# A change to a kernel

A Trainium2 kernel in Tile. Each change is traced through the code before it is run; then its result is given, and at the end why.

## The inputs

From the reference program:

~~~python
kernel_name = 'mk_perceiver_d1_seqx_r2_a373e8'
~~~

The reference program's inputs, by name, type and shape:

~~~text
x: float32 [8, 64, 512]
ctx_1024: float32 [8, 1601, 512]
mask_BxS2_if0: int32 [8, 1601]
L0_xattn_Wk: float32 [512, 512]
L0_xattn_bk: float32 [512]
L0_xattn_Wv: float32 [512, 512]
L0_xattn_bv: float32 [512]
L0_xattn_Wq: float32 [512, 512]
L0_xattn_bq: float32 [512]
L0_xattn_Woff: float32 [80, 512]
L0_xattn_boff: float32 [80]
L0_xattn_Wo: float32 [512, 512]
L0_xattn_bo: float32 [512]
L0_attn_log_A: float32 [512]
L0_attn_W_B: float32 [512, 512]
L0_attn_b_B: float32 [512]
L0_attn_W_C: float32 [512, 512]
L0_attn_b_C: float32 [512]
L0_attn_W_D: float32 [512, 512]
L0_attn_b_D: float32 [512]
L0_attn_log_dt: float32 [1]
L0_ffn_router_weight: float32 [16, 512]
L0_ffn_router_bias: float32 [16]
L0_ffn_w_gate: float32 [16, 256, 512]
L0_ffn_w_up: float32 [16, 256, 512]
L0_ffn_w_down: float32 [16, 512, 256]
~~~

## The kernel

This version passes the check below. Parts that the changes do not touch are left out, as marked.

~~~python
import math
from contextlib import ExitStack
import ml_dtypes
import numpy as np
import concourse.bass as bass
import concourse.bacc as bacc
import concourse.tile as tile
from concourse import mybir
from concourse.bass_utils import run_bass_kernel_spmd
from concourse.masks import make_identity
from concourse._compat import with_exitstack
F32 = mybir.dt.float32
F32R = mybir.dt.float32r
BF16 = mybir.dt.bfloat16
F16 = mybir.dt.float16
I32 = mybir.dt.int32
U32 = mybir.dt.uint32
AF = mybir.ActivationFunctionType
ALU = mybir.AluOpType
AX = mybir.AxisListType
PSUM = bass.MemoryType.PSUM
P = 128
B, Q, D = 8, 64, 512
T = B * Q
H, HD, NK = 16, 32, 5
S = 1601
NC = D // P
NT = T // P
HT = T // 2
E, I = 16, 256
LO_POS, HI_POS = 96, 1569
NQ = NK * Q
BLOCKS = [3, 3, 3, 2, 2, 2] + [1] * 4 + [0] * 6
ORDER = [0, 6, 1, 7, 2, 8, 3, 9, 4, 5]
UNITS = [r for r in ORDER for _ in range(BLOCKS[r])]
NU = len(UNITS)
FEW = [10, 11, 12, 13]
CAP = 32
NM = NU + len(FEW)
NOVER = 15
MAGIC = 12582912.0
NBLK = 13
class Work:
    def __init__(self, nc):
        self.nc = nc
    def split(self, hi, lo, src, lo_eng=None, hi_eng=None):
        nc = self.nc
        if hi_eng is None:
            nc.scalar.copy(hi, src)
        else:
            hi_eng.tensor_copy(hi, src)
        return (lo_eng or nc.vector).tensor_tensor(lo, src, hi, ALU.subtract)
    def mm3(self, out, lh, rh, steps, more_follow=False):
        n = len(steps)
        for i, k in enumerate(steps):
            lhi, llo = lh(k)
            rhi, rlo = rh(k)
            last = i == n - 1 and not more_follow
            self.nc.tensor.matmul(out, lhi, rlo, start=(i == 0), stop=False)
            self.nc.tensor.matmul(out, lhi, rhi, start=False, stop=False)
            self.nc.tensor.matmul(out, llo, rhi, start=False, stop=last)
def layernorms(nc, pool, xs, outs, tag, centred=None):
    V = nc.vector
    n = len(xs)
    mv = pool.tile([P, n, 2], F32, name=f"bmv{tag}", tag=f"bmv{n}")
    for i, x in enumerate(xs):
        st = pool.tile([P, 6], F32, name=f"bst{tag}{i}", tag="bst")
        V.bn_stats(st, x)
        V.bn_aggr(mv[:, i], st)
    if centred:
        for i, x in enumerate(xs):
            V.tensor_scalar(outs[i], x, mv[:, i, 0:1], None, ALU.subtract)
            centred(i, outs[i])
    ve = pool.tile([P, n], F32, name=f"ve{tag}", tag=f"ve{n}")
    V.tensor_scalar(ve, mv[:, :, 1], 1e-5, None, ALU.add)
    xh = pool.tile([P, n], F32, name=f"xh{tag}", tag=f"xh{n}")
    V.tensor_scalar(xh, ve, -0.5, None, ALU.mult)
    sh = pool.tile([P, n], I32, name=f"sh{tag}", tag=f"sh{n}")
    V.tensor_scalar(sh, ve.bitcast(I32), 1, None, ALU.arith_shift_right)
    y = pool.tile([P, n], F32, name=f"y{tag}", tag=f"y{n}")
    V.tensor_scalar(y.bitcast(I32), sh, -1.0, 1597463007.0, ALU.mult, ALU.add)
    t = pool.tile([P, n], F32, name=f"t{tag}", tag=f"t{n}")
    for _ in range(3):
        if n == 1:
            V.scalar_tensor_tensor(t, y, y, xh, ALU.mult, ALU.mult)
        else:
            V.tensor_tensor(t, y, y, ALU.mult)
            V.tensor_tensor(t, t, xh, ALU.mult)
        V.scalar_tensor_tensor(y, t, 1.5, y, ALU.add, ALU.mult)
    if not centred:
        for i, x in enumerate(xs):
            V.tensor_scalar(outs[i], x, mv[:, i, 0:1], y[:, i:i + 1], ALU.subtract, ALU.mult)
    return y
@with_exitstack
def tile_perceiver(ctx: ExitStack, tc: tile.TileContext, a, out, dbg=None):
    nc = tc.nc
    wk = Work(nc)
    dbg = dbg or {}
    V = nc.vector
    const = ctx.enter_context(tc.tile_pool(name="const", bufs=1))
    ident = const.tile([P, P], F32, name="ident")
    make_identity(nc, ident)
    x1 = const.tile([P, NT, D], F32, name="x1")
    xv = a["x"].rearrange("(t p) d -> p t d", p=P)
    cones = const.tile([P, 120], F32, name="cones")
    V.memset(cones, 1.0)
    farflag = const.tile([1, 1], I32, name="farflag")
    small = ctx.enter_context(tc.tile_pool(name="small", bufs=4))
    dram = ctx.enter_context(tc.tile_pool(name="dram", bufs=1, space=bass.MemoryType.DRAM))
    xn2d = dram.tile([T, D], F32, name="xn2d")
    ixd = dram.tile([NT, 80, P], F32, name="ixd")
    pools = {}
    def psum(stack, w, n):
        if w:
            pools["w"] = stack.enter_context(tc.tile_pool(name="psW", bufs=w, space=PSUM))
        pools["n"] = stack.enter_context(tc.tile_pool(name="psN", bufs=n, space=PSUM))
    def wide(nm):
        return pools["w"].tile([P, 1024], F32, name=nm, tag="w")
    def narrow(nm):
        return pools["n"].tile([P, 512], F32, name=nm, tag="n")
    def after(first, second):
        tc.add_manual_dep(second.ins, first.ins.name, mybir.DependencyInfo(
            mybir.DependencyClass.NoSync, mybir.DependencyReason.DATA), reason="order")
    def transposed(xn, hi, lo, tt, nm):
        ps = narrow(f"tr{nm}")
        for c in range(NC):
            nc.tensor.transpose(ps[:, c * P:(c + 1) * P], xn[:, c * P:(c + 1) * P], ident)
        v = ps.rearrange("p (c t) -> p c t", c=NC)
        wk.split(hi[:, :, tt * P:(tt + 1) * P], lo[:, :, tt * P:(tt + 1) * P], v)
    def route_constants():
        c = {}
        for nm, sh, dtp in (("rbR", [P, E], F32), ("c_iota", [P, P], F32), ("c_tri", [P, 2, P], BF16),
                            ("c_jlt", [P, 4, 4], F32), ("c_ndg", [P, 4, 4], F32), ("c_tok", [P, NT], F32),
                            ("c_idx", [P, P], F16), ("c_shift", [CAP, 4, P], BF16), ("c_few", [E, P], BF16),
                            ("c_rev", [1, E], BF16), ("c_c16", [P, P], BF16), ("c_rk", [E, 2, P], BF16),
                            ("c_ecol", [E, 1], BF16)):
            c[nm] = rt.tile(sh, dtp, name=nm)
            nc.sync.dma_start(c[nm], a[nm])
        return c
    rt = ctx.enter_context(tc.tile_pool(name="rt", bufs=1))
    pools["r"] = rt
    lg = rt.tile([P, NT, E], F32, name="lg")
    NK4 = NT * 4
    def r_(shape, nm, dtp=F32):
        return pools["r"].tile([P] + shape, dtp, name=nm, tag=nm)
    def route_half(h, rs):
        if h == 0:
            rs.update(sc=r_([NT, E], "scs"), ch=r_([NT, 4, 4], "ch"), oh=r_([NT, 4, E], "oh"),
                      msk=r_([NT, E], "msk", BF16), jblk=r_([NT, E], "jblk"), rank=r_([NT, E], "rank"),
                      posk=r_([NT, 4], "posk"), R=r_([NK4, P], "R", F16))
# ... lines 151 to 153 left out
        def f_(shape, nm, dtp=F32):
            return rt.tile([P] + shape, dtp, name=f"{nm}{h}", tag=f"{nm}{h}")
# ... lines 156 to 186 left out
        V.tensor_tensor(oh[:, n2].rearrange("p t k e -> p (t k) e"), iot[:, None, 0:E].to_broadcast(sh),
                        idf.rearrange("p t k -> p (t k)")[:, :, None].to_broadcast(sh), ALU.is_equal)
        with nc.allow_low_precision(reason="sums of four numbers 0 or 1 with at most one 1"):
            V.tensor_reduce(msk[:, n2], oh[:, n2].rearrange("p t k e -> p t e k"), axis=AX.X, op=ALU.add)
        pr = narrow(f"rank{h}")
        for t in range(2 * h, 2 * h + 2):
            o_ = pr[:, (t % 2) * E:(t % 2 + 1) * E]
            nc.tensor.matmul(o_, tri[:, 0], msk[:, t], start=True, stop=(t == 0))
            for s_ in range(t):
                nc.tensor.matmul(o_, tri[:, 1], msk[:, s_], start=False, stop=(s_ == t - 1))
        rs[f"pr{h}"] = pr
    def route_places(h, rs):
        oh, jblk, rank, posk, R = (rs[k] for k in ("oh", "jblk", "rank", "posk", "R"))
# ... lines 200 to 204 left out
        tmp = rt.tile([P, 2, 4, E], F32, name=f"tmp{h}", tag=f"tmp{h}")
# ... lines 206 to 211 left out
    def route_order(rs):
# ... lines 213 to 221 left out
        key = rt.tile([E, E + 1], F32, name="key", tag="key")
        V.tensor_copy(key, pk[:E, :E + 1])
        GT = rt.tile([E, E], BF16, name="GT", tag="GT")
# ... lines 225 to 228 left out
        OT = rt.tile([E, E], BF16, name="OT", tag="OT")
        V.tensor_scalar(OT, po[:E, :E], rs["c_tok"][:E, 0:1], -1.0, ALU.subtract, ALU.is_equal)
        OF = rt.tile([E, E], BF16, name="OF", tag="OF")
        V.scalar_tensor_tensor(OF, key[:, :E], 16.0 * (CAP + 1), OT, ALU.is_lt, ALU.mult)
        rc = rt.tile([E, 1], F32, name="rc", tag="rc")
        V.tensor_copy(rc, po[:E, E:E + 1])
        Oc = rt.tile([E, E], BF16, name="Oc", tag="Oc")
# ... lines 236 to 241 left out
        eri = rt.tile([1, E], I32, name="eri", tag="eri")
        V.tensor_copy(eri, pb[0:1, 2 * E:3 * E])
        blk = r_([E], "blk")
        V.tensor_scalar(blk, pk[:, :E], 1.0 / 2048.0, 0.49245, ALU.mult, ALU.add)
        V.tensor_scalar(blk, blk, MAGIC, -MAGIC, ALU.add, ALU.add)
        rs.update(pb=pb, eri=eri, blk=blk)
    def chosen(rs, un, n, nm):
        tmp = r_([NT, 4, E], "tmp")
        unk = r_([NK4], "unk")
        V.tensor_tensor(tmp, rs["oh"], un[:, :, None, :].to_broadcast([P, NT, 4, E]), ALU.mult)
        V.tensor_reduce(unk, tmp.rearrange("p t k e -> p (t k) e"), axis=AX.X, op=ALU.add)
        UO = r_([NK4, n], f"UO{nm}", F16)
        sh = [P, NK4, n]
        V.tensor_tensor(UO, rs["c_idx"][:, None, 1:n + 1].to_broadcast(sh), unk[:, :, None].to_broadcast(sh),
                        ALU.is_equal)
        return UO
    def slot_tokens(rs, UO, n):
        pt = narrow("slots")
        for i in range(NK4):
            nc.tensor.matmul(pt[:, :n], rs["R"][:, i], UO[:, i], start=(i == 0), stop=(i == NK4 - 1))
        return pt
    def slot_weights(rs, UO, n, nm):
        sh = [P, NK4, n]
        VW = r_([NK4, 3, n], f"VW{nm}", BF16)
        for i in range(3):
            V.tensor_tensor(VW[:, :, i], UO, rs["wp"][:, i, :, None].to_broadcast(sh), ALU.mult)
        pw = narrow(f"slotw{nm}")
        for i in range(NK4):
            nc.tensor.matmul(pw[:, :3 * n], rs["R1"][:, i], VW[:, i].rearrange("p v u -> p (v u)"),
                             start=(i == 0), stop=(i == NK4 - 1))
        s3 = r_([3, n], f"s3{nm}")
        V.tensor_copy(s3.rearrange("p v u -> p (v u)"), pw[:, :3 * n])
        return s3
    def summed(s3, sw):
        V.tensor_tensor(sw, s3[:, 0], s3[:, 1], ALU.add)
        V.tensor_tensor(sw, sw, s3[:, 2], ALU.add)
    def scatter_places(tok, sidx, emp):
        V.tensor_scalar(emp, tok, 0.5, 4096.0, ALU.is_lt, ALU.mult)
        return V.scalar_tensor_tensor(sidx, tok, -1.0, emp, ALU.add, ALU.add)
    def route_units(rs):
        pb, jblk = rs["pb"], rs["jblk"]
# ... lines 283 to 289 left out
        UO = chosen(rs, un, NM, "m")
        pt = slot_tokens(rs, UO, NM)
        gidx = r_([NU + 1], "gidx", I32)
        last = V.tensor_scalar(gidx[:, :NU], pt[:, :NU], -1.0, 0.0, ALU.add, ALU.max)
        tok = r_([NM], "tok")
        after(last, V.tensor_copy(tok, pt[:, :NM]))
        rs.update(gidx=gidx, UO=UO, tok=tok, tb=tb, last=last)
    def route_weights(rs):
        oh, sc, UO, R, tok, gidx = (rs[k] for k in ("oh", "sc", "UO", "R", "tok", "gidx"))
        sidx = r_([NU + 1], "sidx", I32)
        emp = r_([NU + 1], "emp")
        scatter_places(tok[:, :NU], sidx[:, :NU], emp[:, :NU])
        R1 = r_([NK4, P], "R1", BF16)
        after(rs["last"], V.tensor_scalar(R1, R, 1.0, None, ALU.min))
        tmp = r_([NT, 4, E], "tmpw")
        after(rs["last"], V.tensor_tensor(tmp, oh, sc[:, :, None, :].to_broadcast([P, NT, 4, E]), ALU.mult))
        wts = r_([NT, 4], "wts")
        wtf = wts.rearrange("p t k -> p (t k)")
        V.tensor_reduce(wtf, tmp.rearrange("p t k e -> p (t k) e"), axis=AX.X, op=ALU.add)
        wsum = r_([NT], "wsum")
        V.tensor_reduce(wsum, wts, axis=AX.X, op=ALU.add)
        V.tensor_scalar(wsum, wsum, 1e-20, None, ALU.add)
        V.reciprocal(wsum, wsum)
        V.tensor_tensor(wts, wts, wsum[:, :, None].to_broadcast([P, NT, 4]), ALU.mult)
        V.tensor_scalar(wts, wts, 2.5, None, ALU.mult)
        wp = r_([3, NK4], "wp", BF16)
        w1 = r_([NK4], "w1")
        V.tensor_copy(wp[:, 0], wtf)
        V.tensor_tensor(w1, wtf, wp[:, 0], ALU.subtract)
        V.tensor_copy(wp[:, 1], w1)
        V.tensor_tensor(wp[:, 2], w1, wp[:, 1], ALU.subtract)
        rs.update(wp=wp, R1=R1)
        s3 = slot_weights(rs, UO, NM, "m")
        sw = r_([NU + 1], "sw")
        summed(s3[:, :, :NU], sw[:, :NU])
        nf = len(FEW)
        few = rt.tile([CAP, 5, nf], BF16, name="few", tag="few")
        hund = rt.tile([CAP, nf], F32, name="hund", tag="hund")
        tf = tok[:CAP, NU:NM]
        V.tensor_scalar(hund, tf, 1.0 / 16.0, -0.46875, ALU.mult, ALU.add)
        V.tensor_scalar(hund, hund, MAGIC, -MAGIC, ALU.add, ALU.add)
        V.tensor_scalar(few[:, 0], hund, 16.0, None, ALU.mult)
        V.scalar_tensor_tensor(few[:, 1], hund, -16.0, tf, ALU.mult, ALU.add)
        V.tensor_copy(few[:, 2:], s3[:CAP, :, NU:NM])
        pf = narrow("few")
        for g in range(nf):
            nc.tensor.matmul(pf[:, :5], rs["c_shift"][:, g], few[:, :, g], start=(g == 0), stop=(g == nf - 1))
        f5 = r_([5], "f5")
        V.tensor_copy(f5, pf[:, :5])
        tfew = r_([1], "tfew")
        V.tensor_tensor(tfew, f5[:, 0:1], f5[:, 1:2], ALU.add)
        V.tensor_scalar(gidx[:, NU:], tfew, -1.0, 0.0, ALU.add, ALU.max)
        scatter_places(tfew, sidx[:, NU:], emp[:, NU:])
        summed(f5[:, 2:, None], sw[:, NU:])
        over = r_([E], "over")
        V.tensor_tensor(over, rs["blk"], rs["tb"][:, 0], ALU.subtract)
        V.tensor_scalar(over, over, 0.0, None, ALU.max)
        oend = r_([E], "oend")
        V.tensor_tensor_scan(oend, rs["c_tri"][:, 1, :E], over, 0.0, ALU.mult, ALU.add)
        nov = rt.tile([1, 1], I32, name="nov", tag="nov")
        V.tensor_copy(nov, oend[0:1, E - 1:E])
        rs.update(sw=sw, sidx=sidx, over=over, oend=oend, nov=nov)
    def route_beyond(rs):
        jblk, tb, over, oend, iot = (rs[k] for k in ("jblk", "tb", "over", "oend", "c_iota"))
        ob = r_([E], "ob")
        V.tensor_tensor(ob, oend, over, ALU.subtract)
        V.scalar_tensor_tensor(ob, ob, 1.0, tb[:, 0], ALU.add, ALU.subtract)
        un, inm = r_([NT, E], "un"), r_([NT, E], "inm")
        shE = [P, NT, E]
        V.tensor_tensor(inm, jblk, tb[:, 0, None, :].to_broadcast(shE), ALU.is_ge)
        V.tensor_tensor(un, jblk, ob[:, None, :].to_broadcast(shE), ALU.add)
        V.tensor_tensor(un, un, inm, ALU.mult)
        UO = chosen(rs, un, NOVER, "o")
        tok = r_([NOVER], "toko")
        V.tensor_copy(tok, slot_tokens(rs, UO, NOVER)[:, :NOVER])
        gidx, sidx, emp, sw = (r_([NOVER], f"{n}o", d) for n, d in (("gidx", I32), ("sidx", I32), ("emp", F32),
                                                                    ("sw", F32)))
        V.tensor_scalar(gidx, tok, -1.0, 0.0, ALU.add, ALU.max)
        scatter_places(tok, sidx, emp)
        summed(slot_weights(rs, UO, NOVER, "o"), sw)
        ex1 = r_([NOVER, E], "ex1")
        V.tensor_tensor(ex1, oend[:, None, :].to_broadcast([P, NOVER, E]),
                        iot[:, 0:NOVER, None].to_broadcast([P, NOVER, E]), ALU.is_le)
        exf = r_([NOVER], "exf")
        V.tensor_reduce(exf, ex1, axis=AX.X, op=ALU.add)
        exi = r_([NOVER], "exi", I32)
        V.tensor_scalar(exi, exf, 15.0, None, ALU.min)
        return gidx, sidx, sw, exi
    def layers(general, rs):
        xs = ExitStack()
        psum(xs, 3, 2)
        xp = xs.enter_context(tc.tile_pool(name="xp", bufs=1))
        w8 = xs.enter_context(tc.tile_pool(name="w8", bufs=1))
        rawp = xs.enter_context(tc.tile_pool(name="rawp", bufs=2))
        def load_split(nm, shape, pool, tag=None, lo_engs=(nc.gpsimd,)):
            raw = rawp.tile(shape, F32, name=f"{nm}r", tag="raw")
            hi = pool.tile(shape, F32R, name=f"{nm}h", tag=(tag or nm) + "h")
            lo = pool.tile(shape, F32R, name=f"{nm}l", tag=(tag or nm) + "l")
            n = shape[1] // len(lo_engs)
            for i, eng in enumerate(lo_engs):
                cs = slice(i * n, (i + 1) * n)
                nc.sync.dma_start(raw[:, cs], a[nm][:, cs])
            for i, eng in enumerate(lo_engs):
                cs = slice(i * n, (i + 1) * n)
                wk.split(hi[:, cs], lo[:, cs], raw[:, cs], lo_eng=eng)
            return hi, lo
        def load(nm, shape, pool, dtp=F32):
            t_ = pool.tile(shape, dtp, name=nm)
            nc.sync.dma_start(t_, a[nm])
            return t_
        ap_ = xs.enter_context(tc.tile_pool(name="ap", bufs=2 if general else 3))
        qT = xp.tile([P, NC, T], F32, name="qT")
        flags = xp.tile([80, 2], F32, name="flags")
        kv = {}
        al = ExitStack()
        kvp = al.enter_context(tc.tile_pool(name="kvp", bufs=2 if general else 4))
        crp = al.enter_context(tc.tile_pool(name="crp", bufs=2))
        def load_ctx(b, src=None):
            cr = crp.tile([P, NC, P], F32, name=f"cr{b}", tag="cr")
            nc.sync.dma_start(cr, a["ctxw"][b] if src is None else src)
            return cr
        def project_kv(b, src=None):
            cr = load_ctx(b, src)
            ch = crp.tile([P, NC, P], F32R, name=f"ch{b}", tag="ch")
            cl = crp.tile([P, NC, P], F32R, name=f"cl{b}", tag="cl")
            wk.split(ch, cl, cr, lo_eng=nc.gpsimd)
            kv[b] = kvp.tile([P, 2, D], F32, name=f"kv{b}", tag="kv")
            for j, (wh, wl) in enumerate((wkk, wvv)):
                ps = narrow(f"kvp{b}{j}")
                wk.mm3(ps, lambda c: (ch[:, c, :], cl[:, c, :]),
                       lambda c: (wh[:, c, :], wl[:, c, :]), range(NC))
                V.tensor_tensor(kv[b][:, j], ps, bkv[:, j], ALU.add)
        with ExitStack() as es:
            ep = es.enter_context(tc.tile_pool(name="ep", bufs=1))
            ip = es.enter_context(tc.tile_pool(name="ip", bufs=2))
# ... lines 425 to 427 left out
            for t in range(2, 4):
                nc.sync.dma_start(x1[:, t, :], xv[:, t, :])
            bq = load("bqT", [P, NC], ep)
            woff = load_split("WoffT", [P, NC, 80], ep, None, (V,))
            wkk = load_split("WkT", [P, NC, D], w8, "wa", (nc.gpsimd, nc.gpsimd))
            boff = load("boff", [80, 2], ep)
            mk = load("maskT", [P, 13, B], ep, I32)
            loc = load("c_loc", [80, Q], ep)
            wvv = load_split("WvT", [P, NC, D], w8, "wb", (nc.gpsimd, nc.gpsimd))
            npos = load("c_npos", [P, 1], xp)
            bkv = load("bkv", [P, 2, D], xp)
            Lf = ep.tile([80, B, Q], F32, name="Lf")
            Lif = ep.tile([80, B, Q], F32, name="Lif")
            def two_parts(nm):
                t_ = ap_.tile([P, 2, NC, HT], F32R, name=f"{nm}hl", tag="A")
                return t_[:, 0], t_[:, 1]
            def lengths():
                mf = ep.tile([P, 13, B], F32, name="mf")
                V.tensor_scalar(mf, mk, -1.0, 1.0, ALU.mult, ALU.add)
                ml = ep.tile([P, B], F32, name="ml")
# ... lines 448 to 450 left out
                L = ep.tile([80, B], F32, name="L")
                V.tensor_scalar(L, lps[:80, :B], -1.0, None, ALU.add)
                V.tensor_copy(Lf, L[:, :, None].to_broadcast([80, B, Q]))
                Li = ep.tile([80, B], F32, name="Li")
                V.reciprocal(Li, L)
                V.tensor_copy(Lif, Li[:, :, None].to_broadcast([80, B, Q]))
            for h in range(2):
                xnh, xnl = two_parts(f"xn{h}")
                xn = [ip.tile([P, D], F32, name=f"xn{2 * h + tt}", tag=f"xn{tt}", bufs=1) for tt in range(2)]
# ... lines 460 to 462 left out
                if h == 0:
                    lengths()
                hs = slice(h * HT, (h + 1) * HT)
                qTh, qTl = two_parts(f"qT{h}")
                for e2 in range(2):
                    ps = narrow(f"qps{h}{e2}")
                    for ee in range(2):
                        e = 2 * e2 + ee
                        wk.mm3(ps[:, ee * HT:(ee + 1) * HT],
                               lambda c: (wq[0][:, c, e * P:(e + 1) * P],
                                          wq[1][:, c, e * P:(e + 1) * P]),
                               lambda c: (xnh[:, c, :], xnl[:, c, :]), range(NC))
                        nc.scalar.activation(qT[:, e, hs], ps[:, ee * HT:(ee + 1) * HT],
                                             AF.Identity, bias=bq[:, e:e + 1])
                    wk.split(qTh[:, 2 * e2:2 * e2 + 2, :], qTl[:, 2 * e2:2 * e2 + 2, :],
                             qT[:, 2 * e2:2 * e2 + 2, hs])
                po = narrow(f"po{h}")
                wk.mm3(po[:80, :HT], lambda c: (woff[0][:, c], woff[1][:, c]),
                       lambda c: (qTh[:, c, :], qTl[:, c, :]), range(NC))
                raw = ip.tile([80, HT], F32, name=f"ix{h}", tag="ix")
                V.tensor_scalar(raw, po[:80, :HT], boff[:, 0:1], boff[:, 1:2], ALU.add, ALU.add)
# ... lines 484 to 487 left out
                u = ip.tile([80, HT], F32, name=f"u{h}", tag="u")
# ... lines 489 to 500 left out
                fl = ip.tile([80, HT], F32, name=f"fl{h}", tag="fl")
# ... lines 502 to 507 left out
        vp = al.enter_context(tc.tile_pool(name="vp", bufs=4))
        qp = al.enter_context(tc.tile_pool(name="qp", bufs=2))
        lp = al.enter_context(tc.tile_pool(name="lp", bufs=1))
        wself = rawp.tile([P, 8, P], F32, name="wself", tag="raw")
        nc.sync.dma_start(wself, a["c_wsel"])
        wsel = lp.tile([P, 8, P], F32R, name="wsel")
        nc.scalar.copy(wsel, wself)
        ssel = load("c_ssel", [P, 60], lp)
        borow = load("bo", [P, D], lp)
        wo = load_split("WoT", [P, NC, D], lp)
        def row_weights(t, q4, minus_pos):
            A = ap_.tile([P, 20, P], F32, name=f"A{t}{q4}", tag="A")
            Af = A.rearrange("p i t -> p (i t)")
            src = ixd[t, q4 * 20:(q4 + 1) * 20].rearrange("(o k) t -> o (k t)", o=1)
            nc.sync.dma_start(Af, src.to_broadcast([P, 20 * P]))
            nc.scalar.activation(Af, Af, AF.Abs, bias=minus_pos)
            V.tensor_scalar(Af, Af, -1.0, 0.0, ALU.add, ALU.min)
            return A
        def sample(t, q4, j, A):
            ps = wide(f"s{t}{q4}{j}").rearrange("p (b n) -> p b n", b=2)[:, :, :NQ]
            for bb in range(2):
                for hh in range(4):
                    col = (q4 * 4 + hh) * HD
                    nc.tensor.matmul(ps[hh * 32:(hh + 1) * 32, bb],
                                     kv[2 * t + bb][:, j, col:col + HD],
                                     A[:, hh * 5:(hh + 1) * 5, bb * Q:(bb + 1) * Q],
                                     start=True, stop=True, tile_position=(0, hh * 32))
            return ps
        def product(t, q4, pk):
            pr = qp.tile([P, 2, NQ], F32, name=f"pr{t}{q4}", tag="pr")
            qv = qT[:, q4, t * P:(t + 1) * P].rearrange("p (b q) -> p b q", b=2)
            V.tensor_tensor(pr.rearrange("p b (k q) -> p b k q", k=NK),
                            pk.rearrange("p b (k q) -> p b k q", k=NK),
                            qv[:, :, None, :].to_broadcast([P, 2, NK, Q]), ALU.mult)
            return pr
        def score(q4, prs, scp):
            for qq, pr in ((q4 - 1, prs[0]), (q4, prs[1])):
                for bb in range(2):
                    g = bb * 2 + qq % 2
                    nc.tensor.matmul(scp[g * 32:(g + 1) * 32, :NQ],
                                     ssel[:, 28 - 4 * (qq // 2):60 - 4 * (qq // 2)], pr[:, bb],
                                     start=(qq < 2), stop=(qq >= 2), tile_position=(0, g * 32))
        def softmax(t, scp):
            sv = scp[:, :NQ].rearrange("p (k q) -> p k q", k=NK)
            mn = small.tile([P, Q], F32, name=f"mn{t}", tag="mn")
            V.tensor_reduce(mn, sv.rearrange("p k q -> p q k"), axis=AX.X, op=ALU.min)
            ex = qp.tile([P, NK, Q], F32, name=f"ex{t}", tag="ex")
            V.tensor_tensor(ex, sv, mn[:, None, :].to_broadcast([P, NK, Q]), ALU.subtract)
            nc.scalar.activation(ex, ex, AF.Exp, scale=-0.5 / math.sqrt(HD))
            sm = small.tile([P, Q], F32, name=f"sm{t}", tag="sm")
            V.tensor_reduce(sm, ex.rearrange("p k q -> p q k"), axis=AX.X, op=ALU.add)
            rc = small.tile([P, Q], F32, name=f"rc{t}", tag="rc")
# ... lines 560 to 562 left out
            ah = qp.tile([P, NQ], F32R, name=f"ah{t}", tag="ah", bufs=1)
            al_ = qp.tile([P, NQ], F32R, name=f"al{t}", tag="al", bufs=1)
            wk.split(ah, al_, ex.rearrange("p k q -> p (k q)"))
            return ah, al_
        def weigh(t, q4, at, svq, cT):
            pb = wide(f"pb{t}{q4}").rearrange("p (b n) -> p b n", b=2)[:, :, :NQ]
            for bb in range(2):
                w = wsel[:, bb * 4 + q4, :]
                nc.tensor.matmul(pb[:, bb], w, at[0], start=True, stop=False)
                nc.tensor.matmul(pb[:, bb], w, at[1], start=False, stop=True)
            pm = qp.tile([P, 2, NQ], F32, name=f"pm{t}{q4}", tag="pm")
            V.tensor_tensor(pm, pb, svq, ALU.mult)
            V.tensor_reduce(cT[:, q4].rearrange("p (b q) -> p b q", b=2),
                            pm.rearrange("p b (k q) -> p b q k", k=NK), axis=AX.X, op=ALU.add)
        def new_cT(t):
            return lp.tile([P, NC, P], F32, name=f"cT{t}", tag="cT")
        def output(t, cT):
            cTh = lp.tile([P, NC, P], F32R, name=f"cTh{t}", tag="cTh")
            cTl = lp.tile([P, NC, P], F32R, name=f"cTl{t}", tag="cTl")
            wk.split(cTh, cTl, cT)
            nc.gpsimd.tensor_tensor(x1[:, t, :], x1[:, t, :], borow, ALU.add)
            po = narrow(f"wo{t}")
            wk.mm3(po, lambda c: (cTh[:, c, :], cTl[:, c, :]),
                   lambda c: (wo[0][:, c, :], wo[1][:, c, :]), range(NC))
            V.tensor_tensor(x1[:, t, :], po, x1[:, t, :], ALU.add)
        ssw = {}
        def ss_weights(i):
            if i == 0:
                ssw["b"] = load_split("WBT", [P, NC, D], w8, "wa")
            elif i == 1:
                ssw["d"] = load_split("WDT", [P, NC, D], w8, "wb")
            else:
                raw = rawp.tile([P, NC, D], F32, name="WCTr", tag="raw")
                nc.sync.dma_start(raw, a["WCT"])
                hi = ap_.tile([P, NC, D], F32R, name="WCTh", tag="A")
                lo = ap_.tile([P, NC, D], F32R, name="WCTl", tag="A")
                wk.split(hi, lo, raw)
                ssw["c"] = hi, lo
        if not general:
            steps = [(t, q4) for t in range(NT) for q4 in range(4)]
            n = len(steps)
            A = {0: row_weights(0, 0, npos), 1: row_weights(0, 1, npos)}
            svs, prs, scps, att, cTs = {}, {}, {}, {}, {}
            for i in range(n + 5):
                if i + 2 < n:
                    A[i + 2] = row_weights(*steps[i + 2], npos)
                if i < n:
# ... lines 610 to 613 left out
                    prs[i] = product(t, q4, pk)
                    pv = sample(t, q4, 1, A.pop(i))
                    svs[i] = vp.tile([P, 2, NQ], F32, name=f"svq{t}{q4}", tag="svq")
                    nc.scalar.copy(svs[i], pv)
                    if q4 % 2:
                        score(q4, (prs.pop(i - 1), prs.pop(i)), scps[t])
                    if q4 == 3:
                        att[t] = softmax(t, scps.pop(t))
                if i >= 4 and i - 4 < n:
                    t, q4 = steps[i - 4]
                    if q4 == 0:
                        cTs[t] = new_cT(t)
                    weigh(t, q4, att[t], svs.pop(i - 4), cTs[t])
                    if q4 == 3:
                        output(t, cTs.pop(t))
                if i in (1, 3, 5, 7):
                    project_kv(4 + i // 2)
                if i in (8, 10, n):
                    ss_weights({8: 0, 10: 1}.get(i, 2))
                if i == 6:
                    rs.update(route_constants())
        else:
            for t in range(NT):
                acc = lp.tile([P, 2, 4, 2, NQ], F32, name=f"acc{t}", tag="acc")
                V.memset(acc, 0.0)
                with tc.For_i(0, NBLK, 1) as i:
                    far = qp.tile([P, 1], F32, name=f"far{t}", tag="far")
# ... lines 641 to 644 left out
                    for q4 in range(4):
                        A = row_weights(t, q4, far)
# ... lines 647 to 660 left out
        if not general:
            fm = small.tile([80, 1], F32, name="flagm", tag="flagm")
# ... lines 663 to 668 left out
        sp = xs.enter_context(tc.tile_pool(name="sp", bufs=1))
        s2h = [xs.enter_context(tc.tile_pool(name=f"s2{h}", bufs=1)) for h in range(2)]
        s2t = xs.enter_context(tc.tile_pool(name="s2t", bufs=2))
        scol = load("scol", [P, 9], sp)
        m0 = load("c_m0", [P, HT], sp)
        bcd = load("bcd", [P, 2, D], sp)
        wr = load("WrT", [P, NC, E], sp)
        dt = sp.tile([P, 1], F32, name="dt")
        nc.scalar.activation(dt, scol[:, 8:9], AF.Exp)
        abar = sp.tile([P, NC], F32, name="abar")
# ... lines 679 to 681 left out
        am = sp.tile([P, NC, HT], F32, name="am")
        nc.gpsimd.tensor_tensor(am, m0[:, None, :].to_broadcast([P, NC, HT]),
                                abar[:, :, None].to_broadcast([P, NC, HT]), ALU.mult)
        bsum = sp.tile([P, D], F32, name="bsum")
# ... lines 686 to 688 left out
        def ss_in(h):
            s2 = s2h[h]
            xh = s2.tile([P, NC, HT], F32R, name=f"sxh{h}", tag="sxh")
            xl = s2.tile([P, NC, HT], F32R, name=f"sxl{h}", tag="sxl")
            xn = [s2.tile([P, D], F32, name=f"sxn{2 * h + tt}", tag=f"sxn{tt}") for tt in range(2)]
            layernorms(nc, small, [x1[:, 2 * h + tt, :] for tt in range(2)], xn, f"s{h}")
            for tt in range(2):
                t = 2 * h + tt
                transposed(xn[tt], xh, xl, tt, f"s{t}")
                nc.gpsimd.tensor_tensor(x1[:, t, :], x1[:, t, :], bsum, ALU.add)
            st[h] = (xh, xl)
        def ss_state(h):
            s2 = s2h[h]
            xh, xl = st[h]
            bu = s2.tile([P, NC, HT], F32, name=f"bu{h}", tag="bu")
            xsc = s2.tile([P, NC, HT], F32, name=f"xsc{h}", tag="xsc")
            xsh = s2.tile([P, NC, HT], F32R, name=f"xsh{h}", tag="xsh")
            xsl = s2.tile([P, NC, HT], F32R, name=f"xsl{h}", tag="xsl")
            for c2 in range(2):
                ps = narrow(f"bu{h}{c2}")
                for cc in range(2):
                    c = 2 * c2 + cc
                    cs = slice(c * P, (c + 1) * P)
                    pc = ps[:, cc * HT:(cc + 1) * HT]
                    wk.mm3(pc, lambda k: (wb[0][:, k, cs], wb[1][:, k, cs]),
                           lambda k: (xh[:, k], xl[:, k]), range(NC))
                    V.tensor_scalar(bu[:, c], pc, scol[:, 4 + c:5 + c], dt, ALU.add, ALU.mult)
                    V.tensor_tensor_scan(xsc[:, c], am[:, c], bu[:, c], 0.0, ALU.mult, ALU.add)
                cs = slice(2 * c2, 2 * c2 + 2)
                wk.split(xsh[:, cs], xsl[:, cs], xsc[:, cs])
            st[h] = (xh, xl, xsh, xsl)
        def ss_out(t):
            xh, xl, xsh, xsl = st[t // 2]
            ts = slice((t % 2) * P, (t % 2 + 1) * P)
            ps = narrow(f"y{t}")
            parts = [(xh, xl, wd, k) for k in range(NC)] + [(xsh, xsl, wc, k) for k in range(NC)]
            wk.mm3(ps, lambda i: (i[0][:, i[3], ts], i[1][:, i[3], ts]),
                   lambda i: (i[2][0][:, i[3]], i[2][1][:, i[3]]), parts)
            V.tensor_tensor(x1[:, t, :], x1[:, t, :], ps, ALU.add)
        def ff_in(t):
            s2 = s2h[t // 2]
            nc.sync.dma_start(out[t * P:(t + 1) * P, :], x1[:, t, :])
            xc = s2.tile([P, D], F32, name=f"fxc{t}", tag=f"sxn{t % 2}")
            pl = narrow(f"lg{t}")
            def logits(i, xc):
                pt = narrow(f"ftr{t}")
                for c in range(NC):
                    nc.tensor.transpose(pt[:, c * P:(c + 1) * P], xc[:, c * P:(c + 1) * P], ident)
                fT = s2t.tile([P, NC, P], F32, name=f"fT{t}", tag="fT")
                nc.scalar.copy(fT.rearrange("p c t -> p (c t)"), pt)
                for c in range(NC):
                    nc.tensor.matmul(pl[:, :E], fT[:, c], wr[:, c], start=(c == 0), stop=(c == NC - 1))
            rstd = layernorms(nc, small, [x1[:, t, :]], [xc], f"f{t}", logits)
            V.tensor_scalar(lg[:, t], pl[:, :E], rstd, None, ALU.mult)
            xn = s2t.tile([P, D], F32, name=f"fxn{t}", tag="fxn")
# ... lines 744 to 759 left out
        route_half(1, rs)
        if "x2" in dbg and not general:
            nc.sync.dma_start(dbg["x2"].rearrange("(t p) d -> p t d", p=P), x1)
        route_order(rs)
        route_places(1, rs)
        route_units(rs)
        xs.close()
    def experts(general, rs):
        ms = ExitStack()
        psum(ms, 0, 8)
        g_ = "g" if general else ""
        er2 = rt.tile([1, E], I32, name="er2", tag="er2")
        after(rs["last"], V.tensor_copy(er2, rs["eri"]))
        pools["r"] = ms.enter_context(tc.tile_pool(name="rm", bufs=1))
        route_weights(rs)
        mr = ms.enter_context(tc.tile_pool(name="mr", bufs=2))
        mg = ms.enter_context(tc.tile_pool(name="mg", bufs=2))
        md = ms.enter_context(tc.tile_pool(name="md", bufs=2))
        mx = ms.enter_context(tc.tile_pool(name="mx", bufs=3))
        mq = ms.enter_context(tc.tile_pool(name="mq", bufs=1))
        NGU = NC * D
        NW = NGU + 2 * D
        first_idx = rs["eri"][0:1, 0:1]
        class Weights:
            def __init__(self, nm, idx):
                self.nm, self.idx = f"{nm}{g_}", idx
            def source(self):
                e = nc.values_load(self.idx, engines=[mybir.EngineType.SP], min_val=0, max_val=15,
                                   skip_runtime_bounds_check_because="an expert's number")
                return a["moe"][bass.ds(e, 1)].rearrange("o p w -> p (o w)")
            def load(self):
                src = self.source()
                self.raw = []
                for p_ in range(3):
                    r = mr.tile([P, 1024], F32, name=f"mr{self.nm}{p_}", tag=f"mr{p_}")
                    nc.sync.dma_start(r, src[:, p_ * 1024:(p_ + 1) * 1024])
                    self.raw.append(r)
            def split(self, part):
                nm = self.nm
                if part == 0:
                    self.gh = mg.tile([P, NGU], F32R, name=f"gh{nm}", tag="gh")
                    self.gl = mg.tile([P, NGU], F32R, name=f"gl{nm}", tag="gl")
                    self.dh = md.tile([P, 2 * D], F32R, name=f"dh{nm}", tag="dh")
                    self.dl = md.tile([P, 2 * D], F32R, name=f"dl{nm}", tag="dl")
                if part < 2:
                    cs = slice(part * 1024, (part + 1) * 1024)
                    h, l = self.gh[:, cs], self.gl[:, cs]
                else:
                    h, l = self.dh, self.dl
                s_ = wk.split(h, l, self.raw[part])
                if self.idx is first_idx:
                    after(rs["last"], s_)
        class Whole(Weights):
            def load(self):
                src = self.source()
                self.raw = mq.tile([P, NW], F32, name=f"mq{self.nm}", tag=f"mq{self.nm}")
                for p_ in range(3):
                    cs = slice(p_ * 1024, (p_ + 1) * 1024)
                    nc.sync.dma_start(self.raw[:, cs], src[:, cs])
        class Unit:
            def __init__(self, nm, w, gidx, sidx, sw):
                self.nm, self.w, self.gidx, self.sidx, self.sw = f"{nm}{g_}", w, gidx, sidx, sw
            def gather(self):
                self.xg = mx.tile([P, D], F32, name=f"xg{self.nm}", tag="xg", bufs=5)
                nc.gpsimd.indirect_dma_start(
                    out=self.xg, out_offset=None, in_=xn2d,
                    in_offset=bass.IndirectOffsetOnAxis(ap=self.gidx, axis=0))
            def rows(self):
                self.xh = mx.tile([P, NC, P], F32R, name=f"mxh{self.nm}", tag="mxh")
                self.xl = mx.tile([P, NC, P], F32R, name=f"mxl{self.nm}", tag="mxl")
                transposed(self.xg, self.xh, self.xl, 0, f"m{self.nm}")
            def gate_up(self, half):
                w = self.w
                if half == 0:
                    self.pg = narrow(f"pg{self.nm}")
                for c in (2 * half, 2 * half + 1):
                    ws = slice(c * D, (c + 1) * D)
                    nc.tensor.matmul(self.pg, self.xh[:, c], w.gl[:, ws], start=(c == 0), stop=False)
                    nc.tensor.matmul(self.pg, self.xh[:, c], w.gh[:, ws], start=False, stop=False)
                    nc.tensor.matmul(self.pg, self.xl[:, c], w.gh[:, ws], start=False, stop=(c == NC - 1))
            def act(self):
                self.hs = mx.tile([P, I], F32, name=f"hs{self.nm}", tag="hs")
                nc.scalar.activation(self.hs, self.pg[:, :I], AF.Silu)
                V.tensor_tensor(self.hs, self.hs, self.pg[:, I:], ALU.mult)
            def turned(self):
                ph = narrow(f"ph{self.nm}")
                for c in range(2):
                    nc.tensor.transpose(ph[:, c * P:(c + 1) * P], self.hs[:, c * P:(c + 1) * P], ident)
                return ph[:, :I]
            def turn(self):
                self.hh = mx.tile([P, I], F32R, name=f"hh{self.nm}", tag="hh")
                self.hl = mx.tile([P, I], F32R, name=f"hl{self.nm}", tag="hl")
                wk.split(self.hh, self.hl, self.turned())
            def down(self):
                w = self.w
                self.py = narrow(f"py{self.nm}")
                wk.mm3(self.py, lambda c: (self.hh[:, c * P:(c + 1) * P], self.hl[:, c * P:(c + 1) * P]),
                       lambda c: (w.dh[:, c * D:(c + 1) * D], w.dl[:, c * D:(c + 1) * D]), range(2))
            def store(self):
                y = mx.tile([P, D], F32, name=f"y{self.nm}", tag="y", bufs=2)
                nc.scalar.activation(y, self.py, AF.Copy, scale=self.sw)
                nc.gpsimd.indirect_dma_start(
                    out=out, out_offset=bass.IndirectOffsetOnAxis(ap=self.sidx, axis=0),
                    in_=y, in_offset=None, compute_op=ALU.add, bounds_check=T - 1, oob_is_err=False)
        class Shared(Unit):
            def quads(self, ps, lhs, k0, kn):
                for k in kn:
                    for g in range(4):
                        gs = slice(g * CAP, (g + 1) * CAP)
                        nc.tensor.matmul(ps[gs, :], lhs[:, k - k0, gs], self.w[g].raw[:, k * D:(k + 1) * D],
                                         start=(k == k0), stop=(k == k0 + lhs.shape[1] - 1),
                                         tile_position=(0, g * CAP))
            def rows(self):
                ps = narrow(f"tr{self.nm}")
                for c in range(NC):
                    nc.tensor.transpose(ps[:, c * P:(c + 1) * P], self.xg[:, c * P:(c + 1) * P], ident)
                self.xT = mx.tile([P, NC, P], F32, name=f"mxT{self.nm}", tag="mxh")
                nc.scalar.copy(self.xT.rearrange("p c t -> p (c t)"), ps)
            def gate_up(self, half):
                if half == 0:
                    self.pg = narrow(f"pg{self.nm}")
                self.quads(self.pg, self.xT, 0, (2 * half, 2 * half + 1))
            def turn(self):
                self.hT = mx.tile([P, 2, P], F32, name=f"mhT{self.nm}", tag="hh")
                nc.scalar.copy(self.hT.rearrange("p c t -> p (c t)"), self.turned())
            def down(self):
                self.py = narrow(f"py{self.nm}")
                self.quads(self.py, self.hT, NC, (NC, NC + 1))
        def run_units(U, loads):
            n = len(U)
            ws, first = [], {}
            for i, un in enumerate(U):
                if isinstance(un.w, Weights) and un.w not in ws:
                    first[i] = len(ws)
                    ws.append(un.w)
            todo = list(ws if loads is None else loads)
            def do(i, f, *args):
                if 0 <= i < n:
                    getattr(U[i], f)(*args)
            def wdo(i, f, *args):
                if i in first:
                    getattr(ws[first[i]], f)(*args)
            def wload(k):
                while todo and (k >= len(ws) or ws[k] in todo):
                    todo.pop(0).load()
            LEAD = 1
            wload(LEAD - 1)
            for i in range(-4, n + 3):
                if i + 2 in first:
                    wload(first[i + 2] + LEAD)
                do(i + 4, "gather")
                do(i - 1, "act")
                wdo(i + 2, "split", 0)
                do(i, "gate_up", 0)
                do(i - 1, "turn")
                do(i - 2, "store")
                wdo(i + 2, "split", 1)
                do(i, "gate_up", 1)
                do(i + 1, "rows")
                wdo(i + 2, "split", 2)
                do(i - 1, "down")
        gidx, sidx, sw = rs["gidx"], rs["sidx"], rs["sw"]
        rw = {r: Weights(f"r{r}", first_idx if r == 0 else er2[0:1, r:r + 1]) for r in ORDER}
        fw = [Whole(f"f{g}", er2[0:1, r:r + 1]) for g, r in enumerate(FEW)]
        def at(u):
            return gidx[:, u:u + 1], sidx[:, u:u + 1], sw[:, u:u + 1]
        units = [Unit(u, rw[r], *at(u)) for u, r in enumerate(UNITS)]
        units.insert(NU - 1, Shared("f", fw, *at(NU)))
        loads = [rw[r] for r in ORDER]
        for g, k in enumerate((8, 7, 5, 3)):
            loads.insert(k, fw[3 - g])
        run_units(units, loads)
        def over_units(by, x0, x1_):
            gi, si, sw_, exi = by
            run_units([Unit(f"x{x}", Weights(f"x{x}", exi[0:1, x:x + 1]), gi[:, x:x + 1], si[:, x:x + 1],
                            sw_[:, x:x + 1]) for x in range(x0, x1_)], None)
        if general:
            over_units(route_beyond(rs), 0, NOVER)
        else:
            nover = nc.values_load(rs["nov"][0:1, 0:1], min_val=0, max_val=NOVER,
                                   skip_runtime_bounds_check_because="only compared")
            with tc.If(nover > 0):
                by = route_beyond(rs)
                over_units(by, 0, 3)
                with tc.If(nover > 3):
                    over_units(by, 3, 6)
                    with tc.If(nover > 6):
                        over_units(by, 6, NOVER)
        ms.close()
        pools["r"] = rt
    state = {}
    layers(False, state)
# ... lines 952 to 957 left out
def layout(x, ctx_1024, mask_BxS2_if0, **w):
# ... lines 959 to 961 left out
    def lhs(m):
        n, k = m.shape
        return np.ascontiguousarray(m.T.reshape(k // P, P, n).transpose(1, 0, 2))
    def percol(v):
        return np.ascontiguousarray(v.reshape(-1, P).T)
    d = {"x": np.ascontiguousarray(x.reshape(T, D))}
    cw = np.concatenate([ctx[:, :LO_POS], ctx[:, HI_POS:]], axis=1)
# ... lines 969 to 1017 left out
    d["c_shift"] = sf.astype(ml_dtypes.bfloat16)
    fw = np.zeros((E, P), f)
    fw[FEW] = 1.0
    d["c_few"] = fw.astype(ml_dtypes.bfloat16)
    d["c_rev"] = (E - 1 - np.arange(E, dtype=f))[None].astype(bf16)
    d["c_c16"] = np.full((P, P), 16.0, f).astype(bf16)
    first = [1 + (UNITS + FEW).index(r) if r in UNITS + FEW else 0 for r in range(E)]
    rk = np.stack([np.array(BLOCKS, f), np.array(first, f)], axis=1)
    d["c_rk"] = np.ascontiguousarray(np.broadcast_to(rk[:, :, None], (E, 2, P))).astype(bf16)
# ... lines 1027 to 1032 left out
    d["c_loc"] = np.ascontiguousarray(np.broadcast_to(np.arange(Q, dtype=f)[None], (80, Q)))
    ws = np.zeros((P, 8, P), f)
    for bb in range(2):
        for q4 in range(4):
            for h4 in range(4):
                ws[32 * (2 * bb + q4 % 2) + 4 * (q4 // 2) + h4, bb * 4 + q4, h4 * 32:(h4 + 1) * 32] = 1.0
    d["c_wsel"] = ws
    ss = np.zeros((P, 60), f)
    ss[np.arange(P), 28 + np.arange(P) // 32] = 1.0
    d["c_ssel"] = ss
    return d
def kernel(**inputs):
    arrays = layout(**inputs)
    nc = bacc.Bacc("TRN2", target_bir_lowering=False, num_devices=1)
    aps = {n: nc.dram_tensor(n, v.shape, mybir.dt.from_np(v.dtype), kind="ExternalInput").ap()
           for n, v in arrays.items()}
    out = nc.dram_tensor("out", (T, D), F32, kind="ExternalOutput").ap()
    with tile.TileContext(nc, schedule_with_timeline_sim=True) as tc:
        tile_perceiver(tc, aps, out)
    r = run_bass_kernel_spmd(nc, [arrays], core_ids=[0])
    return np.asarray(r.results[0]["out"]).reshape(B, Q, D)
~~~

## The check

Each version is built for the chip and then run in the instruction-level simulator with its race detector on. The run must end, and the outputs must be finite and agree with the reference within bounds. A version can fail by a data race, a semaphore race, a deadlock, NaN or inf, wrong values, a read of memory that it has not written, or a refusal by the build. The simulator fills memory that was never written with NaN and refuses most reads of bytes that still belong to an earlier tile. Tile gives a tile its slot at its first write; tiles of one tag take their slots in the order in which the code first writes them, while other ready work may be reordered; a deadlock over slots is found when the kernel is built.

## Change 1, to the kernel above

~~~diff
--- before.py
+++ after.py
@@ -36,6 +36,7 @@
 NU = len(UNITS)
 FEW = [10, 11, 12, 13]
 CAP = 32
+FEWAT = [4, 7, 10, 13]
 NM = NU + len(FEW)
 NOVER = 15
 MAGIC = 12582912.0
@@ -296,11 +297,11 @@
         rs.update(gidx=gidx, UO=UO, tok=tok, tb=tb, last=last)
     def route_weights(rs):
         oh, sc, UO, R, tok, gidx = (rs[k] for k in ("oh", "sc", "UO", "R", "tok", "gidx"))
-        sidx = r_([NU + 1], "sidx", I32)
+        sidx, sw = rs["sidx"], rs["sw"]
         emp = r_([NU + 1], "emp")
         scatter_places(tok[:, :NU], sidx[:, :NU], emp[:, :NU])
         R1 = r_([NK4, P], "R1", BF16)
-        after(rs["last"], V.tensor_scalar(R1, R, 1.0, None, ALU.min))
+        V.tensor_scalar(R1, R, 1.0, None, ALU.min)
         tmp = r_([NT, 4, E], "tmpw")
         after(rs["last"], V.tensor_tensor(tmp, oh, sc[:, :, None, :].to_broadcast([P, NT, 4, E]), ALU.mult))
         wts = r_([NT, 4], "wts")
@@ -320,7 +321,6 @@
         V.tensor_tensor(wp[:, 2], w1, wp[:, 1], ALU.subtract)
         rs.update(wp=wp, R1=R1)
         s3 = slot_weights(rs, UO, NM, "m")
-        sw = r_([NU + 1], "sw")
         summed(s3[:, :, :NU], sw[:, :NU])
         nf = len(FEW)
         few = rt.tile([CAP, 5, nf], BF16, name="few", tag="few")
@@ -348,7 +348,7 @@
         V.tensor_tensor_scan(oend, rs["c_tri"][:, 1, :E], over, 0.0, ALU.mult, ALU.add)
         nov = rt.tile([1, 1], I32, name="nov", tag="nov")
         V.tensor_copy(nov, oend[0:1, E - 1:E])
-        rs.update(sw=sw, sidx=sidx, over=over, oend=oend, nov=nov)
+        rs.update(over=over, oend=oend, nov=nov)
     def route_beyond(rs):
         jblk, tb, over, oend, iot = (rs[k] for k in ("jblk", "tb", "over", "oend", "c_iota"))
         ob = r_([E], "ob")
@@ -768,10 +768,10 @@
         ms = ExitStack()
         psum(ms, 0, 8)
         g_ = "g" if general else ""
+        pools["r"] = ms.enter_context(tc.tile_pool(name="rm", bufs=1))
         er2 = rt.tile([1, E], I32, name="er2", tag="er2")
-        after(rs["last"], V.tensor_copy(er2, rs["eri"]))
-        pools["r"] = ms.enter_context(tc.tile_pool(name="rm", bufs=1))
-        route_weights(rs)
+        erf = [rt.tile([1, 1], I32, name=f"erf{g}", tag=f"erf{g}") for g in range(4)]
+        rs.update(sidx=r_([NU + 1], "sidx", I32), sw=r_([NU + 1], "sw"))
         mr = ms.enter_context(tc.tile_pool(name="mr", bufs=2))
         mg = ms.enter_context(tc.tile_pool(name="mg", bufs=2))
         md = ms.enter_context(tc.tile_pool(name="md", bufs=2))
@@ -809,6 +809,8 @@
                 s_ = wk.split(h, l, self.raw[part])
                 if self.idx is first_idx:
                     after(rs["last"], s_)
+                    if part == 0:
+                        after(s_, V.tensor_copy(er2, rs["eri"]))
         class Whole(Weights):
             def load(self):
                 src = self.source()
@@ -840,7 +842,7 @@
             def act(self):
                 self.hs = mx.tile([P, I], F32, name=f"hs{self.nm}", tag="hs")
                 nc.scalar.activation(self.hs, self.pg[:, :I], AF.Silu)
-                V.tensor_tensor(self.hs, self.hs, self.pg[:, I:], ALU.mult)
+                self.hu = V.tensor_tensor(self.hs, self.hs, self.pg[:, I:], ALU.mult)
             def turned(self):
                 ph = narrow(f"ph{self.nm}")
                 for c in range(2):
@@ -885,14 +887,13 @@
             def down(self):
                 self.py = narrow(f"py{self.nm}")
                 self.quads(self.py, self.hT, NC, (NC, NC + 1))
-        def run_units(U, loads):
+        def run_units(U, hooks={}):
             n = len(U)
             ws, first = [], {}
             for i, un in enumerate(U):
                 if isinstance(un.w, Weights) and un.w not in ws:
                     first[i] = len(ws)
                     ws.append(un.w)
-            todo = list(ws if loads is None else loads)
             def do(i, f, *args):
                 if 0 <= i < n:
                     getattr(U[i], f)(*args)
@@ -900,16 +901,18 @@
                 if i in first:
                     getattr(ws[first[i]], f)(*args)
             def wload(k):
-                while todo and (k >= len(ws) or ws[k] in todo):
-                    todo.pop(0).load()
+                if k < len(ws):
+                    ws[k].load()
             LEAD = 1
             wload(LEAD - 1)
             for i in range(-4, n + 3):
+                do(i + 4, "gather")
+                do(i - 1, "act")
+                if i in hooks:
+                    hooks[i](U[i - 1] if i > 0 else None)
+                wdo(i + 2, "split", 0)
                 if i + 2 in first:
                     wload(first[i + 2] + LEAD)
-                do(i + 4, "gather")
-                do(i - 1, "act")
-                wdo(i + 2, "split", 0)
                 do(i, "gate_up", 0)
                 do(i - 1, "turn")
                 do(i - 2, "store")
@@ -920,19 +923,23 @@
                 do(i - 1, "down")
         gidx, sidx, sw = rs["gidx"], rs["sidx"], rs["sw"]
         rw = {r: Weights(f"r{r}", first_idx if r == 0 else er2[0:1, r:r + 1]) for r in ORDER}
-        fw = [Whole(f"f{g}", er2[0:1, r:r + 1]) for g, r in enumerate(FEW)]
+        fw = [Whole(f"f{g}", erf[g][0:1, 0:1]) for g, r in enumerate(FEW)]
         def at(u):
             return gidx[:, u:u + 1], sidx[:, u:u + 1], sw[:, u:u + 1]
         units = [Unit(u, rw[r], *at(u)) for u, r in enumerate(UNITS)]
         units.insert(NU - 1, Shared("f", fw, *at(NU)))
-        loads = [rw[r] for r in ORDER]
-        for g, k in enumerate((8, 7, 5, 3)):
-            loads.insert(k, fw[3 - g])
-        run_units(units, loads)
+        def load_few(g):
+            def f(u):
+                after(u.hu, V.tensor_copy(erf[g], rs["eri"][0:1, FEW[g]:FEW[g] + 1]))
+                fw[g].load()
+            return f
+        hooks = {i: load_few(g) for g, i in enumerate(FEWAT)}
+        hooks[0] = lambda u: route_weights(rs)
+        run_units(units, hooks)
         def over_units(by, x0, x1_):
             gi, si, sw_, exi = by
             run_units([Unit(f"x{x}", Weights(f"x{x}", exi[0:1, x:x + 1]), gi[:, x:x + 1], si[:, x:x + 1],
-                            sw_[:, x:x + 1]) for x in range(x0, x1_)], None)
+                            sw_[:, x:x + 1]) for x in range(x0, x1_)])
         if general:
             over_units(route_beyond(rs), 0, NOVER)
         else:
~~~

### Trace

1. The hunks, in order.
 - `FEWAT = [4, 7, 10, 13]` is a new constant of loop positions.
 - `route_weights` takes `sidx, sw` from `rs`. The manual edge on the `R1` operation goes, the local `sw` tile goes, and the final `rs.update` no longer carries the two.
 - `experts` opens the `rm` pool before `er2`. It adds four [1,1] I32 tiles `erf0..3` in `rt`, creates `sidx` and `sw` in `rm`, and drops the early `er2` copy and the early `route_weights` call.
 - `Weights.split` writes `er2` after part 0 of the first expert.
 - `act` keeps `self.hu`.
 - `run_units` takes hooks, drops the `todo` list, and moves `wload` after split part 0.
 - `fw` indexes by `erf[g]`; the hooks load `fw[g]`, and hook 0 runs `route_weights`.

2. Layout of units. `BLOCKS` along `ORDER` gives 3+1+3+1+3+1+2+1+2+2 = 19, so NU = 19. `units.insert(NU - 1, ...)` puts the shared unit at index 18 of 20. `first` becomes {0:r0, 3:r6, 4:r1, 7:r7, 8:r2, 11:r8, 12:r3, 14:r9, 15:r4, 17:r5}, which is ten weights. The loop runs i = -4 to 22.

3. Is `er2` written before its first read? `wload(0)` loads r0 through `first_idx`, a slice of `eri`, not `er2`. At i = -2, `i + 2 = 0` is in `first`; `wdo(0, "split", 0)` runs and `after(s_, V.tensor_copy(er2, rs["eri"]))` writes all 16 entries. Only then does `wload(first[0] + 1)` load r6 from `er2[0:1, 6:7]`. The old order, with `wload` first, would have read it too soon; the moved line settles the question. `self.idx is first_idx` holds because `rw[0]` receives that very object.

4. Are all ten weights loaded, each before its split? Loading ws[k+1] follows split 0 of ws[k]: k = 0 at i = -2, k = 1 at i = 1 (r6 splits, r1 loads), k = 2 at i = 2 (r1 splits, r7 loads), and so on to r4 at i = 13, which loads r5. At r5, i = 15, k = 10 and `if k < len(ws)` stops. For `over_units` each unit has its own weights, and the same count works for 3 or for 15.

5. Could the `mr` slots jam? There are two slots per tag `mr0..2`. ws[k+1] takes the slot of ws[k-1], whose three splits are earlier in the code and do not need ws[k+1]. The split tiles `gh` and `dh` have bufs=2: r1's split at i = 2 takes r0's slot, which `gate_up(2)` and `down(2)` still read. Those need r0's weights, unit 2's rows and PSUM slots, none of which comes from r1's split. So the writer waits for work that is free to go ahead, and no cycle forms.

6. The hooks at 4, 7, 10, 13. At i = 4, `do(3, "act")` has just set `U[3].hu`, so `U[i - 1].hu` exists; likewise U[6], U[9], U[12], all ordinary units. The copy writes `erf[g]` from `eri[0:1, FEW[g]:FEW[g] + 1]`, columns 10 to 13, the same numbers that `er2[0:1, r:r+1]` held. `fw[g].load()` then reads `erf[g]`. `g` is bound by `load_few`'s argument, so there is no late binding. `fw` keeps its group order, so quad g still meets the expert whose number stands in column 10+g of `eri`.

7. Does the edge `after(u.hu, copy)` close a loop? `hu` of unit 3 needs r6, loaded at i = -2 and split at i = 1. No predecessor of U[3].hu needs fw0's load. For U[12] the weights r3 load at i = 9 and split at i = 10, before fw3's hook at 13. On the SP side every wait points to earlier work. The shared unit reads `fw[g].raw` in `gate_up` at i = 18, five trips after the last load; `mq` has a distinct tag per expert.

8. Reads of `sidx`, `sw` and the tail of `gidx`. Only slices are taken in `at(u)`; no instruction reads them there. The first `store` is unit 0 at i = 2. Hook 0 runs at i = 0 and writes `sidx[:, :NU]`, `sidx[:, NU:]`, `sw[:, :NU]` and `sw[:, NU:]`, which is all 20 columns. `gidx[:, NU:]` is written there too, and the shared gather comes at i + 4 = 18, so i = 14. Gathers 0 to 4 now precede that write, but they read columns 0 to 4, already written by `last` in `route_units`.

9. What does `route_weights` read in its new place? `tok`, `UO`, `gidx`, `tb` and `last` come from `route_units`; `oh`, `sc`, `R` and `blk` from earlier routing. `rt` is still open and nothing between writes them. `pools["r"]` is still `rm` until `ms.close()`, so its `r_` tiles land as before. Parts of the routing code are left out, but their use here is unchanged. `nov`, `over`, `oend`, `wp` and `R1` are made before `values_load(rs["nov"])` and `route_beyond`, which come after `run_units`.

10. PSUM. Tag `n` has eight one-bank slots. Code order becomes trm0 (i = -1), `slotwm`, `few`, pg0, trm1, pg1, and so on. `slotwm` depends on `R1`, `UO` and `wp` from VectorE, and its release is the copy to `s3`; `few` releases at the copy to `f5`. Neither waits on pg0, so pg0 may start later but never in a ring. `slotwm`, `few` and pg0 each hold one group that starts and stops in its own bank, so among these three the Trainium skill's (PSUM) warning about `first_mm` clearing a bank does not reach another group.

11. The dropped edge on `R1` was of class NoSync, an order only; the data dependency on `R` and the later matmul's on `R1` remain tracked by Tile. `V.tensor_copy(erf[g], ...)` is int32 to int32 at partition 0; numbers up to 15 are exact in the fp32 path that the Trainium skill (VectorE) gives. The `erf` slices are four-byte aligned. Space grows by four tiny tiles only.

12. General path. `experts(True, ...)` remakes `erf` and `er2` by tag in `rt` as `er2` was, and makes fresh `sidx` and `sw`; hook 0 refills `rs` before `route_beyond`. Its call lines are left out, but no printed line breaks.

13. Weighing. No fault stands. The riskiest new access is r6's expert number read from `er2`, closed by `after(s_, V.tensor_copy(er2, rs["eri"]))` standing ahead of the moved `wload`. The forecast is that the version will pass, with slot scheduling around hook 0 as the remaining uncertainty.

Verdict before the run: it passes the check (chance of passing: 88 in 100).

### Result

The version passed the check.

## Why change 1 passed

A near version read memory that it had not written, or went out of bounds:

~~~text
RuntimeError: Attempt to read data for sbuf tensor er2_2224 (id: 351) accessed memory that's uninitialized
~~~

From that version to this one:

~~~diff
--- before.py
+++ after.py
@@ -907,6 +907,4 @@
             wload(LEAD - 1)
             for i in range(-4, n + 3):
-                if i + 2 in first:
-                    wload(first[i + 2] + LEAD)
                 do(i + 4, "gather")
                 do(i - 1, "act")
@@ -914,4 +912,6 @@
                     hooks[i](U[i - 1] if i > 0 else None)
                 wdo(i + 2, "split", 0)
+                if i + 2 in first:
+                    wload(first[i + 2] + LEAD)
                 do(i, "gate_up", 0)
                 do(i - 1, "turn")
~~~

`er2` is now written inside the loop, by the line `after(s_, V.tensor_copy(er2, rs["eri"]))`, which runs when part 0 of the first expert is split at i = -2. In that same trip `wload(first[i + 2] + LEAD)` loads the second expert, r6, whose `source` reads `er2[0:1, 6:7]` through `nc.values_load`. The version holds because `wdo(i + 2, "split", 0)` now stands ahead of that `wload`, so the copy comes first in the code and Tile makes the read depend on it.

The near version differs only in where `wload` stands: first in the trip, ahead of the split. Its read of `er2` then had no earlier write to depend on, and the run stopped with "sbuf tensor er2_2224" being "uninitialized". The message names the tensor; that the reader was r6's load is likely, as it is the first read of `er2` in the code.

The passing kernel also had `wload` at the top of the trip. There `after(rs["last"], V.tensor_copy(er2, rs["eri"]))` stood before `run_units`, so the place of the load did not matter. The deciding rule comes from the code and the message: a read needs its write earlier in the traced code. The chip is not run.

The trace in hindsight. The forecast was right. Step 3 decided it: it put the `er2` copy ahead of r6's load at i = -2 and said the old order "would have read it too soon", which the near version's message bears out. The recount agrees: NU is 19, there are 20 units, ten weights, and i runs from -4 to 22. The pass settles the doubts about slots in steps 5, 7 and 10 as far as the build and the simulator go. Steps 9 and 12 rested partly on left-out lines, the routing code and the call of the general path; whether that path was exercised is not shown.

To carry over. When a change moves a tile's only write into a loop, find the first trip that reads the tile, through an index load as well, and check that the write stands before that read in the code.
